# Pool-queue throttle on the row gathers of the expert-choice phase

A Trainium2 kernel in raw Bass, reviewed for correctness before it was run.

## The reference

~~~python
import numpy as np
import jax
import jax.numpy as jnp
def _softmax(x, axis=-1):
    return jax.nn.softmax(x, axis=axis)
def _gelu(x):
    return jax.nn.gelu(x, approximate=True)
def _silu(x):
    return jax.nn.silu(x)
def _sigmoid(x):
    return jax.nn.sigmoid(x)
def _layernorm(x, axis=-1, eps=1e-05):
    m = jnp.mean(x, axis=axis, keepdims=True)
    v = jnp.var(x, axis=axis, keepdims=True)
    return (x - m) / jnp.sqrt(v + eps)
def _scatter_add(tgt, idx, src, axis=0):
    return tgt.at[idx].add(src)
def _segment_sum(src, seg, n):
    return jax.ops.segment_sum(src, seg, n)
kernel_name = 'mk_audio_tower_d2_tok_audfeat512_r4_c8bde2'
def setup_inputs(seed: int=0):
    np.random.seed(seed)
    _w = jnp.asarray
    def _rec_inputs():
        import jax
        import jax.numpy as jnp
        _rk = jax.random.key(seed)
        x = 3.78913e-05 + 1.00016 * jax.random.normal(jax.random.fold_in(_rk, 1), (16, 750, 64), jnp.float32)
        return x
    x = _rec_inputs()
    def _L0_tok_setup():
        import jax, jax.numpy as jnp
        import numpy as np
        CONTEXT = 5
        DILATION = 1
        EPS = 1e-05
        key = jax.random.key(seed)
        k1, k2, k3 = jax.random.split(key, 3)
        B, T, D, O = (64, 500, 64, 128)
        x = jax.random.normal(k1, (B, T, D), dtype=jnp.float32)
        K = D * CONTEXT
        W = jax.random.normal(k2, (O, K), dtype=jnp.float32) / np.sqrt(K).astype(np.float32)
        b = jax.random.normal(k3, (O,), dtype=jnp.float32) * 0.01
        gamma = jnp.ones((O,), dtype=jnp.float32)
        beta = jnp.zeros((O,), dtype=jnp.float32)
        return {'x': x, 'W': W, 'b': b, 'gamma': gamma, 'beta': beta}
    _L0_tok_all = _L0_tok_setup()
    _L0_tok_in = {k: v for k, v in _L0_tok_all.items() if k in ('W', 'b', 'gamma', 'beta')}
    del _L0_tok_all
    def _L0_attn_setup():
        import jax, jax.numpy as jnp
        import numpy as np
        N, T, C = (8, 512, 128)
        key = jax.random.key(seed)
        ks = jax.random.split(key, 7)
        s = 1.0 / np.sqrt(C)
        return {'x': jax.random.normal(ks[0], (N, T, C), dtype=jnp.float32), 'Wg': jax.random.uniform(ks[1], (3 * C, C), jnp.float32, -s, s), 'bg': jax.random.uniform(ks[2], (3 * C,), jnp.float32, -s, s), 'Wlr': jax.random.uniform(ks[3], (1, C), jnp.float32, -s, s), 'blr': jax.random.uniform(ks[4], (1,), jnp.float32, -s, s), 'Wo': jax.random.uniform(ks[5], (C, C), jnp.float32, -s, s), 'bo': jax.random.uniform(ks[6], (C,), jnp.float32, -s, s)}
    _L0_attn_all = _L0_attn_setup()
    _L0_attn_in = {k: v for k, v in _L0_attn_all.items() if k in ('Wg', 'bg', 'Wlr', 'blr', 'Wo', 'bo')}
    del _L0_attn_all
    def _L0_ffn_setup():
        import jax, jax.numpy as jnp
        import numpy as np
        B, S, D = (8, 2048, 128)
        E, DFF = (16, 128)
        CAPACITY = 2
        key = jax.random.key(seed)
        ks = jax.random.split(key, 4)
        x = jax.random.normal(ks[0], (B, S, D), dtype=jnp.float32)
        gate_weight = jax.random.normal(ks[1], (D, E), dtype=jnp.float32) * 0.006
        w1 = jax.random.normal(ks[2], (E, D, DFF), dtype=jnp.float32) * 0.02
        b1 = jnp.zeros((E, DFF), dtype=jnp.float32)
        w2 = jax.random.normal(ks[3], (E, DFF, D), dtype=jnp.float32) * 0.02
        b2 = jnp.zeros((E, D), dtype=jnp.float32)
        return {'x': x, 'gate_weight': gate_weight, 'w1': w1, 'b1': b1, 'w2': w2, 'b2': b2}
    _L0_ffn_all = _L0_ffn_setup()
    _L0_ffn_in = {k: v for k, v in _L0_ffn_all.items() if k in ('gate_weight', 'w1', 'b1', 'w2', 'b2')}
    del _L0_ffn_all
    def _L1_attn_setup():
        import jax, jax.numpy as jnp
        import numpy as np
        import math
        EMBED = 128
        HEADS = 2
        HEAD_DIM = EMBED // HEADS
        EPS = 1e-05
        def layer_norm(x, g, b):
            mu = jnp.mean(x, axis=-1, keepdims=True)
            var = jnp.var(x, axis=-1, keepdims=True)
            return (x - mu) * jax.lax.rsqrt(var + EPS) * g + b
        key = jax.random.key(seed)
        ks = jax.random.split(key, 16)
        s = 0.02
        inp = {'text_embeds': jax.random.normal(ks[0], (128, 32, EMBED), jnp.float32), 'video_embeds': jax.random.normal(ks[1], (64, 12, EMBED), jnp.float32), 'ln1_g': jnp.ones((EMBED,), jnp.float32), 'ln1_b': jnp.zeros((EMBED,), jnp.float32), 'Wq': jax.random.normal(ks[2], (EMBED, EMBED), jnp.float32) * s, 'bq': jnp.zeros((EMBED,), jnp.float32), 'Wk': jax.random.normal(ks[3], (EMBED, EMBED), jnp.float32) * s, 'bk': jnp.zeros((EMBED,), jnp.float32), 'Wv': jax.random.normal(ks[4], (EMBED, EMBED), jnp.float32) * s, 'bv': jnp.zeros((EMBED,), jnp.float32), 'Wo': jax.random.normal(ks[5], (EMBED, EMBED), jnp.float32) * s, 'bo': jnp.zeros((EMBED,), jnp.float32), 'Wl': jax.random.normal(ks[6], (EMBED, EMBED), jnp.float32) * s, 'bl': jnp.zeros((EMBED,), jnp.float32), 'ln2_g': jnp.ones((EMBED,), jnp.float32), 'ln2_b': jnp.zeros((EMBED,), jnp.float32), 'ln3_g': jnp.ones((EMBED,), jnp.float32), 'ln3_b': jnp.zeros((EMBED,), jnp.float32)}
        return inp
    _L1_attn_all = _L1_attn_setup()
    _L1_attn_in = {k: v for k, v in _L1_attn_all.items() if k in ('video_embeds', 'ln1_g', 'ln1_b', 'Wq', 'bq', 'Wk', 'bk', 'Wv', 'bv', 'Wo', 'bo', 'Wl', 'bl', 'ln2_g', 'ln2_b', 'ln3_g', 'ln3_b')}
    del _L1_attn_all
    def _L1_ffn_setup():
        import jax, jax.numpy as jnp
        import numpy as np
        B, S, H, E, K = (8, 1024, 128, 8, 2)
        key = jax.random.key(seed)
        ks = jax.random.split(key, 7)
        s_h = 1.0 / np.sqrt(H)
        s_2h = 1.0 / np.sqrt(2 * H)
        return {'x': jax.random.normal(ks[0], (B, S, H), dtype=jnp.float32), 'gate_w': jax.random.uniform(ks[1], (H, E), minval=-s_h, maxval=s_h, dtype=jnp.float32), 'gate_b': jax.random.uniform(ks[2], (E,), minval=-s_h, maxval=s_h, dtype=jnp.float32), 'w1': jax.random.uniform(ks[3], (E, H, 2 * H), minval=-s_h, maxval=s_h, dtype=jnp.float32), 'b1': jax.random.uniform(ks[4], (E, 2 * H), minval=-s_h, maxval=s_h, dtype=jnp.float32), 'w2': jax.random.uniform(ks[5], (E, 2 * H, H), minval=-s_2h, maxval=s_2h, dtype=jnp.float32), 'b2': jax.random.uniform(ks[6], (E, H), minval=-s_2h, maxval=s_2h, dtype=jnp.float32)}
    _L1_ffn_all = _L1_ffn_setup()
    _L1_ffn_in = {k: v for k, v in _L1_ffn_all.items() if k in ('gate_w', 'gate_b', 'w1', 'b1', 'w2', 'b2')}
    del _L1_ffn_all
    return {'x': x, 'L0_tok_W': _L0_tok_in['W'], 'L0_tok_b': _L0_tok_in['b'], 'L0_tok_gamma': _L0_tok_in['gamma'], 'L0_tok_beta': _L0_tok_in['beta'], 'L0_attn_Wg': _L0_attn_in['Wg'], 'L0_attn_bg': _L0_attn_in['bg'], 'L0_attn_Wlr': _L0_attn_in['Wlr'], 'L0_attn_blr': _L0_attn_in['blr'], 'L0_attn_Wo': _L0_attn_in['Wo'], 'L0_attn_bo': _L0_attn_in['bo'], 'L0_ffn_gate_weight': _L0_ffn_in['gate_weight'], 'L0_ffn_w1': _L0_ffn_in['w1'], 'L0_ffn_b1': _L0_ffn_in['b1'], 'L0_ffn_w2': _L0_ffn_in['w2'], 'L0_ffn_b2': _L0_ffn_in['b2'], 'L1_attn_video_embeds': _L1_attn_in['video_embeds'], 'L1_attn_ln1_g': _L1_attn_in['ln1_g'], 'L1_attn_ln1_b': _L1_attn_in['ln1_b'], 'L1_attn_Wq': _L1_attn_in['Wq'], 'L1_attn_bq': _L1_attn_in['bq'], 'L1_attn_Wk': _L1_attn_in['Wk'], 'L1_attn_bk': _L1_attn_in['bk'], 'L1_attn_Wv': _L1_attn_in['Wv'], 'L1_attn_bv': _L1_attn_in['bv'], 'L1_attn_Wo': _L1_attn_in['Wo'], 'L1_attn_bo': _L1_attn_in['bo'], 'L1_attn_Wl': _L1_attn_in['Wl'], 'L1_attn_bl': _L1_attn_in['bl'], 'L1_attn_ln2_g': _L1_attn_in['ln2_g'], 'L1_attn_ln2_b': _L1_attn_in['ln2_b'], 'L1_attn_ln3_g': _L1_attn_in['ln3_g'], 'L1_attn_ln3_b': _L1_attn_in['ln3_b'], 'L1_ffn_gate_w': _L1_ffn_in['gate_w'], 'L1_ffn_gate_b': _L1_ffn_in['gate_b'], 'L1_ffn_w1': _L1_ffn_in['w1'], 'L1_ffn_b1': _L1_ffn_in['b1'], 'L1_ffn_w2': _L1_ffn_in['w2'], 'L1_ffn_b2': _L1_ffn_in['b2']}
def reference(x, L0_tok_W, L0_tok_b, L0_tok_gamma, L0_tok_beta, L0_attn_Wg, L0_attn_bg, L0_attn_Wlr, L0_attn_blr, L0_attn_Wo, L0_attn_bo, L0_ffn_gate_weight, L0_ffn_w1, L0_ffn_b1, L0_ffn_w2, L0_ffn_b2, L1_attn_video_embeds, L1_attn_ln1_g, L1_attn_ln1_b, L1_attn_Wq, L1_attn_bq, L1_attn_Wk, L1_attn_bk, L1_attn_Wv, L1_attn_bv, L1_attn_Wo, L1_attn_bo, L1_attn_Wl, L1_attn_bl, L1_attn_ln2_g, L1_attn_ln2_b, L1_attn_ln3_g, L1_attn_ln3_b, L1_ffn_gate_w, L1_ffn_gate_b, L1_ffn_w1, L1_ffn_b1, L1_ffn_w2, L1_ffn_b2):
    import jax
    import jax.numpy as jnp
    def _L0_tok_ref(x, W, b, gamma, beta):
        import jax, jax.numpy as jnp
        import numpy as np
        CONTEXT = 5
        DILATION = 1
        EPS = 1e-05
        B, T, D = x.shape
        new_T = T - DILATION * (CONTEXT - 1)
        win = jnp.concatenate([x[:, i * DILATION:i * DILATION + new_T, :] for i in range(CONTEXT)], axis=-1)
        y = jnp.einsum('btk,ok->bto', win, W) + b
        y = jax.nn.relu(y)
        mean = jnp.mean(y, axis=(0, 1))
        var = jnp.mean(jnp.square(y - mean), axis=(0, 1))
        y = (y - mean) * jax.lax.rsqrt(var + EPS) * gamma + beta
        return y
    def _L0_attn_ref(x, Wg, bg, Wlr, blr, Wo, bo):
        import jax, jax.numpy as jnp
        import numpy as np
        N, T, C = (8, 512, 128)
        g = x @ Wg.T + bg
        q, k, v = jnp.split(g, 3, axis=-1)
        lr = x @ Wlr.T + blr
        k = k / jnp.linalg.norm(k, axis=-1, keepdims=True)
        def step(S, kv_t):
            k_t, v_t = kv_t
            u_t = v_t - jnp.einsum('nc,ncd->nd', k_t, S)
            S = S + k_t[:, :, None] * u_t[:, None, :]
            return (S, u_t)
        S0 = jnp.zeros((x.shape[0], C, C), dtype=x.dtype)
        _, u = jax.lax.scan(step, S0, (k.transpose(1, 0, 2), v.transpose(1, 0, 2)))
        u = u.transpose(1, 0, 2)
        kv = jnp.einsum('ntk,ntv->nkv', k, lr * u)
        y = jnp.einsum('nsk,nkv->nsv', q, kv)
        return y @ Wo.T + bo
    def _L0_ffn_ref(x, gate_weight, w1, b1, w2, b2):
        import jax, jax.numpy as jnp
        import numpy as np
        B, S, D = (8, 2048, 128)
        E, DFF = (16, 128)
        CAPACITY = 2
        Bx, Sx, Dx = x.shape
        num_experts = gate_weight.shape[1]
        k = Sx // num_experts * CAPACITY
        logits = jnp.einsum('bsd,de->bse', x, gate_weight)
        affinity = jax.nn.softmax(logits, axis=-1).transpose(0, 2, 1)
        gating, index = jax.lax.top_k(affinity, k)
        x_in = jnp.take_along_axis(x[:, None, :, :], index[..., None], axis=2)
        h = jax.nn.gelu(jnp.einsum('bekd,edh->bekh', x_in, w1) + b1[None, :, None, :])
        x_e = jnp.einsum('bekh,ehd->bekd', h, w2) + b2[None, :, None, :]
        weighted = gating[..., None] * x_e
        out = jnp.zeros_like(x)
        idx_flat = index.reshape(Bx, num_experts * k)
        vals_flat = weighted.reshape(Bx, num_experts * k, Dx)
        out = out.at[jnp.arange(Bx)[:, None], idx_flat].add(vals_flat)
        return out
    def _L1_attn_ref(text_embeds, video_embeds, ln1_g, ln1_b, Wq, bq, Wk, bk, Wv, bv, Wo, bo, Wl, bl, ln2_g, ln2_b, ln3_g, ln3_b):
        import jax, jax.numpy as jnp
        import numpy as np
        import math
        EMBED = 128
        HEADS = 2
        HEAD_DIM = EMBED // HEADS
        EPS = 1e-05
        def layer_norm(x, g, b):
            mu = jnp.mean(x, axis=-1, keepdims=True)
            var = jnp.var(x, axis=-1, keepdims=True)
            return (x - mu) * jax.lax.rsqrt(var + EPS) * g + b
        t = layer_norm(text_embeds, ln1_g, ln1_b)
        vd = layer_norm(video_embeds, ln1_g, ln1_b)
        T, Nw, _ = t.shape
        V, Fr, _ = vd.shape
        q = (t @ Wq.T + bq).reshape(T, Nw, HEADS, HEAD_DIM)
        k = (vd @ Wk.T + bk).reshape(V, Fr, HEADS, HEAD_DIM)
        v = (vd @ Wv.T + bv).reshape(V, Fr, HEADS, HEAD_DIM)
        logits = jnp.einsum('avhd,bthd->abhvt', k, q) / math.sqrt(HEAD_DIM)
        weights = jax.nn.softmax(logits, axis=3)
        attn = jnp.einsum('avhd,abhvt->abhtd', v, weights)
        attn = attn.transpose(0, 1, 3, 2, 4).reshape(V, T, Nw, EMBED)
        attn = attn.mean(axis=0)
        o = attn @ Wo.T + bo
        o = layer_norm(o, ln2_g, ln2_b)
        lin = o @ Wl.T + bl
        out = layer_norm(o + lin, ln3_g, ln3_b)
        return out
    def _L1_ffn_ref(x, gate_w, gate_b, w1, b1, w2, b2):
        import jax, jax.numpy as jnp
        import numpy as np
        B, S, H, E, K = (8, 1024, 128, 8, 2)
        logits = jnp.einsum('bsh,he->bse', x, gate_w) + gate_b
        topk_vals, topk_idx = jax.lax.top_k(logits, K)
        topk_weights = jax.nn.softmax(topk_vals, axis=-1)
        mask = jax.nn.one_hot(topk_idx, E, dtype=topk_weights.dtype)
        weights = jnp.einsum('bske,bsk->bse', mask, topk_weights)
        h = jax.nn.relu(jnp.einsum('bsh,ehf->bsef', x, w1) + b1)
        expert_out = jnp.einsum('bsef,efh->bseh', h, w2) + b2
        return jnp.einsum('bseh,bse->bsh', expert_out, weights)
    h = _L0_tok_ref(x, L0_tok_W, L0_tok_b, L0_tok_gamma, L0_tok_beta)
    h = h + _L0_attn_ref(_layernorm(h, axis=-1), L0_attn_Wg, L0_attn_bg, L0_attn_Wlr, L0_attn_blr, L0_attn_Wo, L0_attn_bo)
    h = h + _L0_ffn_ref(_layernorm(h, axis=-1), L0_ffn_gate_weight, L0_ffn_w1, L0_ffn_b1, L0_ffn_w2, L0_ffn_b2)
    h = h + _L1_attn_ref(_layernorm(h, axis=-1), L1_attn_video_embeds, L1_attn_ln1_g, L1_attn_ln1_b, L1_attn_Wq, L1_attn_bq, L1_attn_Wk, L1_attn_bk, L1_attn_Wv, L1_attn_bv, L1_attn_Wo, L1_attn_bo, L1_attn_Wl, L1_attn_bl, L1_attn_ln2_g, L1_attn_ln2_b, L1_attn_ln3_g, L1_attn_ln3_b)
    h = h + _L1_ffn_ref(_layernorm(h, axis=-1), L1_ffn_gate_w, L1_ffn_gate_b, L1_ffn_w1, L1_ffn_b1, L1_ffn_w2, L1_ffn_b2)
    return h
_drawn_inputs = setup_inputs
def setup_inputs(seed=0):
    import zlib
    import numpy as np
    out = dict(_drawn_inputs(seed))
    spreads = {'L0_tok_gamma': (1.0, 0.2),
     'L0_tok_beta': (0.0, 0.1),
     'L0_ffn_b1': (0.0, 0.8),
     'L0_ffn_b2': (0.0, 0.8),
     'L1_attn_ln1_g': (1.0, 0.6),
     'L1_attn_ln1_b': (0.0, 0.402),
     'L1_attn_bq': (0.0, 0.8),
     'L1_attn_bk': (0.0, 0.8),
     'L1_attn_bv': (0.0, 0.1),
     'L1_attn_bo': (0.0, 0.1),
     'L1_attn_bl': (0.0, 0.1),
     'L1_attn_ln2_g': (1.0, 0.2),
     'L1_attn_ln2_b': (0.0, 0.1),
     'L1_attn_ln3_g': (1.0, 0.2),
     'L1_attn_ln3_b': (0.0, 0.1)}
    factors = {'L0_tok_b': 4.088,
     'L0_ffn_gate_weight': 8.0,
     'L0_ffn_w1': 8.0,
     'L0_ffn_w2': 8.0,
     'L1_attn_video_embeds': 7.487,
     'L1_attn_Wq': 8.0,
     'L1_attn_Wk': 8.0,
     'L1_attn_Wv': 2.88,
     'L1_ffn_gate_b': 3.655,
     'L1_ffn_b1': 8.0,
     'L1_ffn_b2': 5.737}
    for name, (base, spread) in spreads.items():
        noise = np.random.default_rng([zlib.crc32(name.encode()), seed]).standard_normal(out[name].shape)
        drawn = base * np.exp(spread * noise) if base else spread * noise
        out[name] = jnp.asarray(drawn.astype(out[name].dtype))
    for name, factor in factors.items():
        out[name] = (out[name] * factor).astype(out[name].dtype)
    return out
~~~

## The kernel before

This version passed the check below.

Parts that the change does not touch are left out, as marked.

~~~python
from contextlib import ExitStack
import numpy as np
import concourse.bass as bass
from concourse import mybir
ALU = mybir.AluOpType
ACT = mybir.ActivationFunctionType
F32 = mybir.dt.float32
BF16 = mybir.dt.bfloat16
AX_X = mybir.AxisListType.X
P = 128
B = 16
T_IN = 750
CTX = 5
T = T_IN - CTX + 1
C = 128
NC = 6
LAST = T - (NC - 1) * P
TP = NC * P
NCH = B * NC
PAIRS = B // 2
HALF_T = T // 2
EVEN = ((0, HALF_T + 1), (HALF_T + 1, HALF_T - 1))
GC = 3
GW = GC * P
HALF = P // 2
LEVELS = (2, 4, 8, 16, 32, 64)
NL = len(LEVELS)
E0 = 16
CAP = T // E0 * 2
E1 = 8
NV = 64
FR = 12
NFREE = (384, T - 384)
EPS = 1e-5
# ... lines 35 to 38 left out
def phase_scope(nc, k):
# ... lines 40 to 42 left out
    def sb(name, shape, dt=F32):
        return stack.enter_context(nc.sbuf_tensor(name, shape, dt))
    def sem(name):
        taken.append(stack.enter_context(nc.semaphore(name)))
# ... lines 47 to 52 left out
def conv_phase(nc, k):
    stack, sb, sem = phase_scope(nc, k)
    with stack:
# ... lines 56 to 58 left out
        RING = 3
# ... lines 60 to 321 left out
def delta_phase(nc, k):
    stack, sb, sem = phase_scope(nc, k)
    with stack:
        BS = 16
        BIG = 2 * BS
        NB = P // BS
        HB = NB // 2 * 12
        INV = 2 * (BS - 2) + 1
# ... lines 330 to 338 left out
        NT = sb("NT", [P, 12, P])
        D = sb("D", [P, 12, P])
        DT = sb("DT", [P, 12, P])
        W = sb("W", [P, 12, HALF])
        R = sb("R", [P, 2, P])
# ... lines 344 to 347 left out
        UU = sb("UU", [P, 2, 2 * P])
        S = sb("S", [P, 2, P])
        kvs = sb("kvs", [P, 2, P])
        PT = sb("PT", [P, 2, P + 1])
        M = sb("M", [P, 2, P])
# ... lines 353 to 362 left out
        LV = NL + 1
# ... lines 364 to 373 left out
        UP = 2 * (NC - 1)
# ... lines 375 to 787 left out
class ExpertOrder:
    TILES = 2 * E0 * CAP // P
    BATCHES = 6
    def __init__(self):
        half = (self.TILES + 1) // 2
        self.batch = []
        for g in range(self.BATCHES):
            lows = [t for t in (2 * g, 2 * g + 1) if t < half - 1]
            highs = [t for t in (half - 1 + 2 * g, half + 2 * g) if t < self.TILES]
            self.batch.append((lows, highs))
    def count(self, g):
        return len(self.batch[g][0]) + len(self.batch[g][1])
    def batch_of(self, tile):
# ... lines 801 to 862 left out
def expert_choice_phase(nc, k):
    stack, sb, sem = phase_scope(nc, k)
    with stack:
        F32R = mybir.dt.float32r
        HB = B // 2
        order = ExpertOrder()
        units = order.units()
        TILES = order.TILES
        HT = TILES * PAIRS // 2
        SEL = 5
        rounds = (CAP + 7) // 8
        EW = 2 * CAP
        TW = T + 2
        PIECES = order.pieces()
        nt = NormTranspose(nc, k, "r_", sb, sem)
        yT = [sb(f"x_yT{q}", [P, 2 * NC * P * 2]) for q in range(2)]
        aff = yT[0][:, 0:NC * B * E0].rearrange("p (c m) -> p c m", c=NC)
        z = yT[0][:, NC * B * E0:].rearrange("p (m e) -> p m e", e=E0)
        zs = sb("zs", [P, 3, NCH])
        sel = sb("x_sel", [P, SEL, TW], F32R)
        AF = (yT[1][:, 0:T], sb("x_af", [P, T])[:, :])
        HP = PAIRS // 2
        HCH = NCH // 2
        PICKS = 3 * rounds - 1
        FIRST_PICKS = 15
        places = sb("places", [P, rounds * 8], mybir.dt.uint32)
        pack = sb("pack", [P, 2, 2, rounds * 8])
        listed = sb("listed", [HT, 2, P])
        base = sb("x_base", [P, 2 * HT])
        iota = sb("iota", [P, TW])
        place = sb("place", [P, 2 * HT])
        rowf = sb("rowf", [P, HT])
        rowu = sb("rowu", [P, 2 * HT], mybir.dt.uint32)
        gates = sb("gates", [P, 2 * HT])
        xg = sb("xg", [P, order.BATCHES * 4, C])
        xgT = sb("xgT", [P, TILES, P])
        hid = sb("hid", [P, 4, EW])
        yh = sb("x_yh", [P, 8, C], F32R)
        yl = sb("x_yl", [P, 8, C], F32R)
        oT = sb("x_oT", [P, TW])
        lg_ps, lg_free, chain, expd = (sem(x) for x in ("lg_ps", "lg_free", "sm_chain", "sm_exp"))
        af_ps, af_ready, picked, packed = (sem(x) for x in ("af_ps", "af_ready", "picked", "packed"))
        kept = [sem(f"xs_kept{g}") for g in range(4)]
        tables, listed_out, listed_in = sem("g_tables"), [sem("lo0"), sem("lo1")], [sem("li0"), sem("li1")]
        row_ps, row_moved, row_ready = sem("row_ps"), sem("row_moved"), sem("row_ready")
        got = [sem(f"got{g}") for g in range(order.BATCHES)]
        t_ps, t_moved, hid_ps, hid_ready, o_ps, o_ready = (
            sem(x) for x in ("g_t_ps", "g_t_moved", "g_hid_ps", "g_hid_ready", "g_o_ps", "g_o_ready"))
        y_ps, y_high, y_low, chosen, spread, sum_moved, b_ps, h_added, counted = (
            sem(x) for x in ("g_y_ps", "g_y_high", "g_y_low", "g_chosen", "g_spread", "g_sum_moved", "g_b_ps",
                             "gh_added", "g_counted"))
        xs_b = k.xs.rearrange("(b t) d -> b t d", t=T)
        flat = xgT[:].rearrange("p t s -> p (t s)").rearrange("p (b n) -> p b n", b=2)
        def expert_major(p):
            return yT[p % 2][:, 0:2 * E0 * CAP].rearrange("p (b n) -> p b n", b=2)
        def turned_tiles(p, g):
            return range(4 * g, min(4 * g + 4, TILES))
        def column(p, tile):
            return p * TILES + tile
        def chunk(i, g, j):
            return (i * 2 + g // 2) * NC + (g % 2) * GC + j
        with nc.Block() as block:
            @block.sync
            def _(sp):
                sp.dma_start(base[:], k.expert_base).then_inc(tables, 16)
                sp.dma_start(iota[:], k.token_iota.partition_broadcast(P)).then_inc(tables, 16)
                for i in range(PAIRS):
                    for g in range(4):
                        b = i * 2 + g // 2
                        sp.wait_ge(nt.normed, i * 4 + (g + 1))
                        if g % 2 == 0:
                            sp.dma_start(xs_b[b, 0:GW, :].rearrange("(j p) d -> p j d", p=P),
                                         nt.xl[:, g]).then_inc(kept[g], 16)
                        else:
                            sp.dma_start(xs_b[b, GW:GW + 2 * P, :].rearrange("(j p) d -> p j d", p=P),
                                         nt.xl[:, g, 0:2, :]).then_inc(kept[g], 16)
                            sp.dma_start(xs_b[b, T - LAST:T, :], nt.xl[0:LAST, g, 2, :]).then_inc(kept[g], 16)
                for hf in range(2):
                    sp.wait_ge(packed, hf + 1)
                    sp.dma_start(k.lists[hf].rearrange("a (p k) -> p a k", k=CAP),
                                 pack[:, hf, :, 0:CAP]).then_inc(listed_out[hf], 16)
                    sp.wait_ge(listed_out[hf], 16)
                    if hf:
                        sp.wait_ge(row_ps, hf)
                    sp.dma_start(listed[:], k.lists[hf].rearrange("a (t s) -> t a s", s=P)).then_inc(listed_in[hf], 16)
            @block.vector
            def _(dve):
                for i in range(HP):
                    for g in range(4):
                        if i:
                            dve.wait_ge(nt.turned, (i - 1) * 4 + (g + 1))
                            dve.wait_ge(kept[g], i * 16 * (1 + g % 2))
                        for j in range(GC):
                            at = chunk(i, g, j)
                            last = nc.vector.tensor_scalar(
                                nt.xl[:, g, j, :], k.h[:, at // NC, at % NC, :], k.rstd[:, at:at + 1],
                                k.mean[:, at:at + 1], ALU.mult, ALU.add)
                        last.then_inc(nt.normed, 1)
                def softmax(hf):
                    part = z[:, hf * HCH:(hf + 1) * HCH, :]
                    top, total, inv = (zs[:, q, hf * HCH:(hf + 1) * HCH] for q in range(3))
                    dve.wait_ge(lg_free, HP * (hf + 1) + 1)
                    nc.vector.tensor_reduce(top, part, AX_X, ALU.max).then_inc(chain, 1)
                    dve.wait_ge(chain, 5 * hf + 1)
                    nc.vector.tensor_tensor(part, part, top[:, :, None].to_broadcast([P, HCH, E0]),
                                            ALU.subtract).then_inc(chain, 1)
                    dve.wait_ge(expd, hf + 1)
                    nc.vector.tensor_reduce(total, part, AX_X, ALU.add).then_inc(chain, 1)
                    dve.wait_ge(chain, 5 * hf + 3)
                    nc.vector.reciprocal(inv, total).then_inc(chain, 1)
                    dve.wait_ge(chain, 5 * hf + 4)
                    nc.vector.tensor_tensor(
                        aff.rearrange("p c (b e) -> p b c e", e=E0)[:, hf * HB:(hf + 1) * HB],
                        part.rearrange("p (b c) e -> p b c e", c=NC),
                        inv.rearrange("p (b c) -> p b c", c=NC)[:, :, :, None].to_broadcast([P, HB, NC, E0]),
                        ALU.mult).then_inc(chain, 1)
                def pick(hf, n):
                    r, step = divmod(n, 3)
                    best = pack[:, hf, 1, r * 8:(r + 1) * 8]
                    if n == 0:
                        dve.wait_ge(af_ready, hf + 1)
                    if hf or n:
                        dve.wait_ge(picked, hf * PICKS + n)
                    if step == 0:
                        nc.vector.max(best, AF[hf]).then_inc(picked, 1)
                    elif step == 1:
                        nc.vector.max_index(places[:, r * 8:(r + 1) * 8], best, AF[hf]).then_inc(picked, 1)
                    else:
                        nc.vector.match_replace(AF[hf], best, AF[hf], -1.0).then_inc(picked, 1)
                    if n == PICKS - 1:
                        dve.wait_ge(picked, (hf + 1) * PICKS)
                        nc.vector.tensor_copy(pack[:, hf, 0, :], places[:, :]).then_inc(packed, 1)
                        dve.wait_ge(packed, hf + 1)
                softmax(0)
                for n in range(PICKS):
                    pick(0, n)
                softmax(1)
                for n in range(FIRST_PICKS):
                    pick(1, n)
                dve.wait_ge(tables, 32)
                dve.wait_ge(row_moved, 1)
                for p, kind, x in units:
                    if kind == "turned":
                        dve.wait_ge(y_high, order.tiles_until(p * order.BATCHES + x + 1))
                        if (p, x) == (HP, 0):
                            dve.wait_ge(row_moved, 2)
                        for tile in turned_tiles(p, x):
                            col = column(p, tile)
                            if col >= 8:
                                dve.wait_ge(spread, order.spreads(col - 7))
                            nc.vector.scalar_tensor_tensor(
                                out=yl[:, col % 8, :], in0=k.ps[:, 1 + x % 2, (tile % 4) * P:(tile % 4 + 1) * P],
                                scalar=gates[:, col:col + 1], in1=yh[:, col % 8, :].bitcast(F32),
                                op0=ALU.mult, op1=ALU.subtract).then_inc(y_low, 1)
                        for tile in turned_tiles(p, x):
                            col = column(p, tile)
                            if col >= SEL:
                                dve.wait_ge(spread, order.spreads(col - SEL + 1))
                            nc.vector.tensor_scalar(sel[:, col % SEL, :], iota[:, :], place[:, col:col + 1], None,
                                                    ALU.is_equal).then_inc(chosen, 1)
                            if col % 2 == 0 and FIRST_PICKS + col // 2 < PICKS:
                                pick(1, FIRST_PICKS + col // 2)
                    elif kind == "added":
                        par, s = x
                        b = 2 * p + par
                        dve.wait_ge(b_ps, 2 * b + s + 1)
                        bank = k.ps[:, 7, 0:GW].rearrange("p (c d) -> p c d", d=C)
                        if s == 0:
                            hh = k.h[:, b, 0:GC, :]
                            nc.vector.tensor_tensor(hh, hh, bank, ALU.add).then_inc(h_added, 1)
                        else:
                            hh = k.h[:, b, GC:NC - 1, :]
                            nc.vector.tensor_tensor(hh, hh, bank[:, 0:GC - 1, :], ALU.add)
                            hh = k.h[0:LAST, b, NC - 1, :]
                            nc.vector.tensor_tensor(hh, hh, bank[0:LAST, GC - 1, :], ALU.add).then_inc(h_added, 1)
                        dve.wait_ge(h_added, 2 * b + s + 1)
                        for c in range(GC * s, GC * s + GC):
                            last = nc.vector.bn_stats(k.st[:, b * NC + c, :], k.h[:, b, c, :])
                        last.then_inc(counted, 1)
                dve.wait_ge(counted, 2 * B)
            @block.gpsimd
            def _(pool):
                def rows_of(hf):
                    pool.wait_ge(row_moved, hf + 1)
                    if hf == 0:
                        pool.wait_ge(tables, 32)
                    nc.gpsimd.tensor_tensor(rowf[:, :], place[:, hf * HT:(hf + 1) * HT],
                                            base[:, hf * HT:(hf + 1) * HT], ALU.add).then_inc(row_ready, 1)
                    pool.wait_ge(row_ready, 2 * hf + 1)
                    nc.gpsimd.tensor_copy(rowu[:, hf * HT:(hf + 1) * HT], rowf[:, :]).then_inc(row_ready, 1)
                    pool.wait_ge(row_ready, 2 * hf + 2)
                for p in range(PAIRS):
                    if p % HP == 0:
                        for g in range(4):
                            pool.wait_ge(kept[g], 16 * (1 + g % 2) * (p + HP))
                        rows_of(p // HP)
                    for g in range(order.BATCHES):
                        if p:
                            pool.wait_ge(t_ps, (p - 1) * order.BATCHES + g + 1)
                        lows, highs = order.batch[g]
                        for j, tile in enumerate(lows + highs):
                            col = column(p, tile)
                            nc.gpsimd.indirect_dma_start(
                                out=xg[:, 4 * g + j, :], out_offset=None, in_=k.xs,
                                in_offset=bass.IndirectOffsetOnAxis(ap=rowu[:, col:col + 1], axis=0),
                            ).then_inc(got[g], 16)
                        pool.wait_ge(got[g], 16 * order.count(g) * (p + 1))
            @block.scalar
            def _(act):
                def normed(i, g):
                    act.wait_ge(nt.turned, (i - 1) * 4 + (g + 1))
                    act.wait_ge(kept[g], i * 16 * (1 + g % 2))
                    for j in range(GC):
                        at = chunk(i, g, j)
                        last = nc.scalar.activation(nt.xl[:, g, j, :], k.h[:, at // NC, at % NC, :], ACT.Identity,
                                                    bias=k.mean[:, at:at + 1], scale=k.rstd[:, at:at + 1])
                    last.then_inc(nt.normed, 1)
                def logits(i):
                    act.wait_ge(lg_ps, i + 1)
                    nc.scalar.activation(z[:, i * 12:(i + 1) * 12, :],
                                         k.ps[:, 4, 0:12 * E0].rearrange("p (m e) -> p m e", e=E0),
                                         ACT.Copy).then_inc(lg_free, 1)
                def exponent(hf):
                    act.wait_ge(chain, 5 * hf + 2)
                    part = z[:, hf * HCH:(hf + 1) * HCH, :]
                    nc.scalar.activation(part, part, ACT.Exp).then_inc(expd, 1)
                def affinities(hf):
                    act.wait_ge(af_ps, hf + 1)
                    nc.scalar.activation(AF[hf], k.psf[:, 5 * 512:5 * 512 + T], ACT.Copy).then_inc(af_ready, 1)
                act.sem_inc(lg_free, 1)
                for i in range(PAIRS):
                    nt.scalar(act, i)
                    ahead = HP <= i + 1 < PAIRS
                    if ahead:
                        normed(i + 1, 0)
                    logits(i)
                    if ahead:
                        normed(i + 1, 1)
                    if i == HP - 1:
                        exponent(0)
                    if ahead:
                        normed(i + 1, 2)
                        normed(i + 1, 3)
                    if i == HP - 1:
                        affinities(0)
                def move_rows(hf):
                    act.wait_ge(row_ps, hf + 1)
                    nc.scalar.activation(gates[:, hf * HT:(hf + 1) * HT], k.ps[:, 7, P:P + HT], ACT.Copy)
                    nc.scalar.activation(place[:, hf * HT:(hf + 1) * HT], k.ps[:, 7, 0:HT],
                                         ACT.Copy).then_inc(row_moved, 1)
                exponent(1)
                move_rows(0)
                affinities(1)
                for p, kind, x in units:
                    if kind == "rows":
                        move_rows(x)
                    elif kind == "gathered":
                        act.wait_ge(t_ps, p * order.BATCHES + x + 1)
                        lows, highs = order.batch[x]
                        nc.scalar.activation(xgT[:, lows[0]:lows[-1] + 1, :],
                                             k.ps[:, 0, 0:len(lows) * P].rearrange("p (t s) -> p t s", s=P), ACT.Copy)
                        nc.scalar.activation(xgT[:, highs[0]:highs[-1] + 1, :],
                                             k.ps[:, 0, len(lows) * P:order.count(x) * P].rearrange(
                                                 "p (t s) -> p t s", s=P), ACT.Copy).then_inc(t_moved, 1)
                    elif kind == "hidden":
                        n = p * E0 + x
                        act.wait_ge(hid_ps, n + 1)
                        if n >= 4:
                            act.wait_ge(o_ps, n - 3)
                        nc.scalar.activation(hid[:, n % 4, :], k.ps[:, 3, 0:EW],
                                             ACT.Gelu_apprx_tanh, bias=k.b1_0[:, x:x + 1]).then_inc(hid_ready, 1)
                    elif kind == "output":
                        n = p * E0 + x
                        act.wait_ge(o_ps, n + 1)
                        if p == 1 and x == 0:
                            act.wait_ge(packed, 1)
                        if p >= 2 and x == 0:
                            act.wait_ge(y_ps, (p - 1) * order.BATCHES)
                        nc.scalar.activation(expert_major(p)[:, :, x * CAP:(x + 1) * CAP],
                                             k.ps[:, 4, 0:EW].rearrange(
                                                 "p (b n) -> p b n", b=2),
                                             ACT.Identity, bias=k.b2_0[:, x:x + 1]).then_inc(o_ready, 1)
                    elif kind == "turned":
                        act.wait_ge(y_ps, p * order.BATCHES + x + 1)
                        for tile in turned_tiles(p, x):
                            col = column(p, tile)
                            if col >= 8:
                                act.wait_ge(spread, order.spreads(col - 7))
                            nc.scalar.activation(yh[:, col % 8, :], k.ps[:, 1 + x % 2, (tile % 4) * P:(tile % 4 + 1) * P],
                                                 ACT.Copy, scale=gates[:, col:col + 1]).then_inc(y_high, 1)
                    elif kind == "spread":
                        tile, par, lo, hi = PIECES[x]
                        b = 2 * p + par
                        if hi + tile * P == (par + 1) * E0 * CAP:
                            act.wait_ge(spread, p * len(PIECES) + x + 1)
                            if b:
                                act.wait_ge(b_ps, 2 * b)
                            nc.scalar.activation(oT[:, :].rearrange("p (s n) -> p s n", s=2), k.ps[:, 5:7, 0:TW // 2],
                                                 ACT.Copy).then_inc(sum_moved, 1)
            @block.tensor
            def _(pe):
                def affinities(hf):
                    pe.wait_ge(chain, 5 * hf + 5)
                    if hf:
                        pe.wait_ge(af_ready, hf)
                    for c in range(NC):
                        n = rows(c)
                        last = nc.tensor.transpose(k.psf[:, 5 * 512 + c * P:5 * 512 + c * P + n],
                                                   aff[0:n, c, hf * P:(hf + 1) * P], k.ident[0:n, 0:n])
                    last.then_inc(af_ps, 1)
                for i in range(PAIRS):
                    if i == HP:
                        affinities(0)
                    nt.tensor(pe, i)
                    pe.wait_ge(lg_free, i + 1)
                    for m in range(12):
                        if m % GC == 0:
                            pe.wait_ge(nt.moved, i * 4 + (m // GC + 1))
                        par, c = m // NC, m % NC
                        last = nc.tensor.matmul(k.ps[:, 4, m * E0:m * E0 + P], nt.xT[:, par, c * P:(c + 1) * P],
                                                k.gate0[:, :], start=True, stop=True)
                    last.then_inc(lg_ps, 1)
                def turn_rows(hf):
                    pe.wait_ge(listed_in[hf], 16)
                    if hf:
                        pe.wait_ge(row_moved, hf)
                        pe.wait_ge(h_added, 2 * (2 * 2) + 2)
                    for a in range(2):
                        last = nc.tensor.transpose(k.ps[:, 7, a * P:a * P + HT], listed[:, a, :],
                                                   k.ident[0:HT, 0:HT])
                    last.then_inc(row_ps, 1)
                turn_rows(0)
                affinities(1)
                pe.wait_ge(af_ready, 2)
                for p, kind, x in units:
                    if kind == "rows":
                        turn_rows(x)
                    elif kind == "gathered":
                        n = p * order.BATCHES + x
                        pe.wait_ge(got[x], 16 * order.count(x) * (p + 1))
                        if n:
                            pe.wait_ge(t_moved, n)
                        for j in range(order.count(x)):
                            last = nc.tensor.transpose(k.ps[:, 0, j * P:(j + 1) * P], xg[:, 4 * x + j, :], k.ident[:, :])
                        last.then_inc(t_ps, 1)
                    elif kind == "hidden":
                        n = p * E0 + x
                        pe.wait_ge(t_moved, p * order.BATCHES + order.batches_for(x))
                        if n:
                            pe.wait_ge(hid_ready, n)
                        nc.tensor.matmul(k.ps[:, 3, 0:EW].rearrange("p (b n) -> p b n", b=2),
                                         k.w1_0[:, x, :], flat[:, :, x * CAP:(x + 1) * CAP],
                                         start=True, stop=True).then_inc(hid_ps, 1)
                    elif kind == "output":
                        n = p * E0 + x
                        pe.wait_ge(hid_ready, n + 1)
                        if n:
                            pe.wait_ge(o_ready, n)
                        nc.tensor.matmul(k.ps[:, 4, 0:EW], k.w2_0[:, x, :],
                                         hid[:, n % 4, :], start=True, stop=True).then_inc(o_ps, 1)
                    elif kind == "turned":
                        tiles = turned_tiles(p, x)
                        pe.wait_ge(o_ready, p * E0 + max(order.experts_for(t) for t in tiles))
                        n = p * order.BATCHES + x
                        if n >= 2:
                            pe.wait_ge(y_low, order.tiles_until(n - 1))
                        y = yT[p % 2]
                        for t in tiles:
                            last = nc.tensor.transpose(k.ps[:, 1 + x % 2, (t % 4) * P:(t % 4 + 1) * P],
                                                       y[:, t * P:(t + 1) * P], k.ident[:, :])
                        last.then_inc(y_ps, 1)
                    elif kind == "spread":
                        tile, par, lo, hi = PIECES[x]
                        col, b = column(p, tile), 2 * p + par
                        begins = lo + tile * P == par * E0 * CAP
                        ends = hi + tile * P == (par + 1) * E0 * CAP
                        pe.wait_ge(y_low, col + 1)
                        pe.wait_ge(chosen, col + 1)
                        if begins and b:
                            pe.wait_ge(sum_moved, b)
                        for y in (yh, yl):
                            for s in range(2):
                                last = nc.tensor.matmul(
                                    k.ps[:, 5 + s, 0:TW // 2], y[lo:hi, col % 8, :],
                                    sel[lo:hi, col % SEL, s * (TW // 2):(s + 1) * (TW // 2)],
                                    start=begins and y is yh, stop=ends and y is yl)
                        last.then_inc(spread, 1)
                    elif kind == "added":
                        par, s = x
                        b = 2 * p + par
                        pe.wait_ge(sum_moved, b + 1)
                        if b or s:
                            pe.wait_ge(h_added, 2 * b + s)
                        if (b, s) in ((0, 0), (5, 0)):
                            pe.wait_ge(row_moved, 1 if b == 0 else 2)
                        for j in range(GC):
                            n = rows(GC * s + j)
                            o = (GC * s + j) * P
                            last = nc.tensor.transpose(k.ps[0:n, 7, j * P:(j + 1) * P], oT[:, o:o + n], k.ident[:, :])
                        last.then_inc(b_ps, 1)
def video_phase(nc, k):
    stack, sb, sem = phase_scope(nc, k)
    with stack:
        st = sb("vst", [P, NC, 6])
        mv = sb("vmv", [P, NC, 2])
        r1 = sb("vr1", [P, NC])
        r2 = sb("vr2", [P, NC])
# ... lines 1270 to 1330 left out
def attention_phase(nc, k):
    stack, sb, sem = phase_scope(nc, k)
    with stack:
# ... lines 1334 to 1350 left out
        ST = 2 * NC
        FB = FR // 3
# ... lines 1353 to 1535 left out
class TailOrder:
    PROLOGUE = [("turn_o", 0, 0), ("turn_o", 1, 0), ("lin", 0, 0), ("lin", 1, 0), ("turn_x", 0, 0), ("turn_x", 1, 0),
                ("logits", 0, 0)]
    BY_VECTOR = ("lin", "logits", "bias")
# ... lines 1540 to 1577 left out
def tail_phase(nc, k):
    stack, sb, sem = phase_scope(nc, k)
    with stack:
        F32R = mybir.dt.float32r
        order = TailOrder()
        PRO = len(order.PROLOGUE)
# ... lines 1584 to 1606 left out
        U = 2 * E1
        SMALL, RANKS, RANKED = 10, 18, 12
        ROOT = (2, 3, 1)
# ... lines 1610 to 1948 left out
def audio_tower(nc, a, out):
    k = Ctx()
    with ExitStack() as ctx:
        def sb(name, shape, dt=F32):
            return ctx.enter_context(nc.sbuf_tensor(name, shape, dt))
        k.out = out
        k.xT = a["xT"]
        k.ps = ctx.enter_context(nc.psum_tensor("banks", [P, 8, 512], F32))[:]
# ... lines 1957 to 1962 left out
        k.w_in = ctx.enter_context(nc.semaphore("w_in"))
        k.rest_in = ctx.enter_context(nc.semaphore("rest_in"))
        k.stored = ctx.enter_context(nc.semaphore("stored"))
        k.norm_chain, k.norm_rooted = (
            ctx.enter_context(nc.semaphore(x)) for x in ("norm_chain", "norm_rooted"))
# ... lines 1968 to 2037 left out
        k.xs = nc.dram_tensor("xs", (B * T, C), F32, kind="Internal").ap()
        k.blocks = nc.dram_tensor("blocks", (2, 4, 12, 32, 32), F32, kind="Internal").ap()
        k.lists = nc.dram_tensor("lists", (2, 2, E0 * (B // 2) * CAP), F32, kind="Internal").ap()
# ... lines 2041 to 2046 left out
        with ExitStack() as att:
            k.big = att.enter_context(nc.sbuf_tensor("o_all", [P, B, NC, C], F32))
# ... lines 2049 to 2069 left out
def kernel(**inputs):
# ... lines 2071 to 2099 left out
    aps = {n: nc.dram_tensor(f"in_{n}", v.shape, mybir.dt.from_np(v.dtype), kind="ExternalInput").ap()
           for n, v in lay.items()}
    out = nc.dram_tensor("out", (B, T, C), F32, kind="ExternalOutput").ap()
# ... lines 2103 to 2106 left out
~~~

## The change

The Pool engine gathers 128-row token tiles from `k.xs` into `xg`, in six batches per pair of sequences, and TensorE transposes each batch once its gathers have landed. The change lets Pool move on to the next batch when all but one of the current batch's gathers have been counted, so that generating the next descriptors overlaps the tail of the last transfer. TensorE keeps its own wait for the complete batch, so data readiness is still decided there.

~~~diff
--- before.py
+++ after.py
@@ -1065,9 +1065,9 @@
                             nc.gpsimd.indirect_dma_start(
                                 out=xg[:, 4 * g + j, :], out_offset=None, in_=k.xs,
                                 in_offset=bass.IndirectOffsetOnAxis(ap=rowu[:, col:col + 1], axis=0),
                             ).then_inc(got[g], 16)
-                        pool.wait_ge(got[g], 16 * order.count(g) * (p + 1))
+                        pool.wait_ge(got[g], 16 * (order.count(g) * (p + 1) - 1))
             @block.scalar
             def _(act):
                 def normed(i, g):
                     act.wait_ge(nt.turned, (i - 1) * 4 + (g + 1))
~~~

## The check

The check is the build for the chip, then a run in the instruction-level simulator with its race detector on. The run must end, and the outputs must be finite and agree with the reference within bounds. The ways it can end:

A. it passes
B. a data race: two accesses to the same memory (SBUF, PSUM or DRAM) that nothing orders, a PSUM bank conflict among them
C. a semaphore race: a wait that different increments can meet, or an increment or clear that is not ordered with a wait and can change what the wait sees
D. deadlock or hang: instructions wait on each other for ever, whether the build finds the cycle, the simulator stops, or the run times out
E. NaN or inf turns up in an output or on the way
F. wrong values: finite, but they differ from the reference by more than the check allows
G. a read of memory that was never written or still holds another tile's data, or an access out of bounds
H. the build refuses the kernel: no space, an operand or instruction that the hardware rules do not allow, or a check of the builder such as low-precision accumulation
I. the chip stops the program with an error

## The review, before the run

**Counts.** `CAP = 746 // 16 * 2 = 92`, so `TILES = 2*16*92/128 = 23` and `half = 12`. Batches 0 to 4 hold two lows and two highs, so count 4. Batch 5 holds low 10 and highs 21 and 22, so count 3. The total is 23, as required. Each gather adds 16 to `got[g]`, so after trip p the semaphore stands at 64(p+1), or 48(p+1) for g = 5. The new Pool wait asks for 64(p+1) - 16, or 48(p+1) - 16. It is always reachable, so there is no deadlock.

**xg, read after write.** TensorE reads `xg[:, 4 * x + j, :]` after `pe.wait_ge(got[x], 16 * order.count(x) * (p + 1))`. That is the full count and is unchanged. Only all gathers of the trip together can meet it. Safe.

**xg, reuse.** Before trip p writes slot group g again, Pool waits `t_ps` for `(p - 1) * order.BATCHES + g + 1`. That increment sits on the last transpose of the batch, which follows the full `got` wait. The old gathers have therefore landed and been read. The looser wait does not weaken this.

**got[g] across trips.** Trip p+1's increments are issued after the same `t_ps` wait, so TensorE has already consumed trip p's full count. No increment of a later trip can fill an earlier wait.

**rowu.** `rows_of(1)` writes columns HT to 2·HT. A straggler from trip 3 reads columns below 4·23 = 92 = HT, so the two are disjoint. `rowf` is read only by the Pool copy, whose completion is waited on through `row_ready`. Safe.

**k.xs.** The `kept[g]` waits stand ahead of the first gather of each half: 64 or 128 at p = 0, and 128 or 256 at p = 4. They are unchanged.

**End of the phase.** Pool may leave with one gather of the last batch uncounted, but TensorE waits for its full count before finishing. Shapes, dtypes, PSUM banks and numerics are untouched.

**The Pool wait itself.** This place deserves the least trust. In trip 0, batch 0, four gathers are issued back to back, and each adds 16 to `got[0]`. Nothing orders their completions.

The old wait at 64 needed all four, so it had one meaning. The new wait at 48 can be met by gathers {0,1,2}, {0,1,3}, {0,2,3} or {1,2,3}. On the chip, 48 can even be made of partial engine counts from all four. The Trainium skill's DMA page says that a semaphore shared by DMAs in flight can reach a threshold through a later DMA's early completions, and that issue order on one queue does not order completion.

For g = 5 the wait is at 32 of 48, again two of three. Every trip repeats the pattern: at p = 1, g = 0 the base is 64 and the wait is 112 of 128.

The remaining waits on DMA semaphores in this phase sit at the end of a complete group: `tables` at 32, `kept[g]` at multiples of 16 or 32, and `listed_out` and `listed_in` one per half. This is now the only one in the shown code that falls inside a set of unordered increments.

No memory access depends on which gathers met the wait, because TensorE and `t_ps` carry the real ordering. The outputs would be right. A detector that checks semaphores as well as memory should still reject a wait that different increments can meet, and the fourth increment is not ordered with it. The way out is a detector that treats gathers on one Pool queue as completing in order. The threshold would then name the first three, and the kernel would pass.

Chances: A 27%, B 3%, C 66%, D 1%, E 0%, F 1%, G 1%, H 1%, I 0%.

Forecast: C.

## The result

The version failed with a semaphore race.

~~~text
SemaphoreRace: Pool (I-7564) waits for semaphore $189 got0 >= 48, which can be met by Pool (I-7552) (incremented it to 16), Pool (I-7555) (incremented it to 32), Pool (I-7558) (incremented it to 48) and also by Pool (I-7555) (incremented it to 32), Pool (I-7558) (incremented it to 48), Pool (I-7561) (incremented it to 64): on hardware the wait may pass after either.
~~~

## The repair

A later version passed the same check. Against the failing version:

~~~diff
--- before.py
+++ after.py
@@ -900,18 +900,19 @@
         yh = sb("x_yh", [P, 8, C], F32R)
         yl = sb("x_yl", [P, 8, C], F32R)
         oT = sb("x_oT", [P, TW])
         lg_ps, lg_free, chain, expd = (sem(x) for x in ("lg_ps", "lg_free", "sm_chain", "sm_exp"))
         af_ps, af_ready, picked, packed = (sem(x) for x in ("af_ps", "af_ready", "picked", "packed"))
         kept = [sem(f"xs_kept{g}") for g in range(4)]
         tables, listed_out, listed_in = sem("g_tables"), [sem("lo0"), sem("lo1")], [sem("li0"), sem("li1")]
         row_ps, row_moved, row_ready = sem("row_ps"), sem("row_moved"), sem("row_ready")
         got = [sem(f"got{g}") for g in range(order.BATCHES)]
+        got_last = [sem(f"got_last{g}") for g in range(order.BATCHES)]
         t_ps, t_moved, hid_ps, hid_ready, o_ps, o_ready = (
             sem(x) for x in ("g_t_ps", "g_t_moved", "g_hid_ps", "g_hid_ready", "g_o_ps", "g_o_ready"))
         y_ps, y_high, y_low, chosen, spread, sum_moved, b_ps, h_added, counted = (
             sem(x) for x in ("g_y_ps", "g_y_high", "g_y_low", "g_chosen", "g_spread", "g_sum_moved", "g_b_ps",
                              "gh_added", "g_counted"))
         xs_b = k.xs.rearrange("(b t) d -> b t d", t=T)
         flat = xgT[:].rearrange("p t s -> p (t s)").rearrange("p (b n) -> p b n", b=2)
         def expert_major(p):
             return yT[p % 2][:, 0:2 * E0 * CAP].rearrange("p (b n) -> p b n", b=2)
@@ -1059,20 +1060,20 @@
                     for g in range(order.BATCHES):
                         if p:
                             pool.wait_ge(t_ps, (p - 1) * order.BATCHES + g + 1)
                         lows, highs = order.batch[g]
                         for j, tile in enumerate(lows + highs):
                             col = column(p, tile)
                             nc.gpsimd.indirect_dma_start(
                                 out=xg[:, 4 * g + j, :], out_offset=None, in_=k.xs,
                                 in_offset=bass.IndirectOffsetOnAxis(ap=rowu[:, col:col + 1], axis=0),
-                            ).then_inc(got[g], 16)
-                        pool.wait_ge(got[g], 16 * (order.count(g) * (p + 1) - 1))
+                            ).then_inc(got_last[g] if j + 1 == order.count(g) else got[g], 16)
+                        pool.wait_ge(got[g], 16 * (order.count(g) - 1) * (p + 1))
             @block.scalar
             def _(act):
                 def normed(i, g):
                     act.wait_ge(nt.turned, (i - 1) * 4 + (g + 1))
                     act.wait_ge(kept[g], i * 16 * (1 + g % 2))
                     for j in range(GC):
                         at = chunk(i, g, j)
                         last = nc.scalar.activation(nt.xl[:, g, j, :], k.h[:, at // NC, at % NC, :], ACT.Identity,
                                                     bias=k.mean[:, at:at + 1], scale=k.rstd[:, at:at + 1])
@@ -1193,19 +1194,20 @@
                     last.then_inc(row_ps, 1)
                 turn_rows(0)
                 affinities(1)
                 pe.wait_ge(af_ready, 2)
                 for p, kind, x in units:
                     if kind == "rows":
                         turn_rows(x)
                     elif kind == "gathered":
                         n = p * order.BATCHES + x
-                        pe.wait_ge(got[x], 16 * order.count(x) * (p + 1))
+                        pe.wait_ge(got[x], 16 * (order.count(x) - 1) * (p + 1))
+                        pe.wait_ge(got_last[x], 16 * (p + 1))
                         if n:
                             pe.wait_ge(t_moved, n)
                         for j in range(order.count(x)):
                             last = nc.tensor.transpose(k.ps[:, 0, j * P:(j + 1) * P], xg[:, 4 * x + j, :], k.ident[:, :])
                         last.then_inc(t_ps, 1)
                     elif kind == "hidden":
                         n = p * E0 + x
                         pe.wait_ge(t_moved, p * order.BATCHES + order.batches_for(x))
                         if n:
~~~

## Which parts matter

Each of these was run through the same check:

- only the part of the repair at lines 909 to 909 (from `t_ps, t_moved, hid_ps, hid_ready, o_ps, o_ready = (`) of the failing version: failed with a semaphore race, as before
- the repair without its part at lines 1068 to 1069 (from `).then_inc(got[g], 16)`) of the failing version: failed with a semaphore race, as before
- the repair without its part at lines 1202 to 1202 (from `pe.wait_ge(got[x], 16 * order.count(x) * (p + 1))`) of the failing version: deadlocked ("DeadlockException: Deadlock detected! / simulate(): machine quiescent with 37 timeline(s) still parked — deadlock: /   core 0 I-24932: parked on DeviceAcquire { device: Engine { engine: Activation, component: WAIT_STAGE }, role: OTHER, parts: DeviceParts { mask: 65535, mode: 0 } }")

## Why

**The fault.** In each trip p and batch g, Pool issues `order.count(g)` gathers. Each ends in `.then_inc(got[g], 16)`, and nothing orders their completions. The changed line is `pool.wait_ge(got[g], 16 * (order.count(g) * (p + 1) - 1))`. It asks for one gather fewer than the batch has.

With `CAP` = 92 there are 23 tiles, and batch 0 holds four. In trip 0, `got[0]` starts at zero, so the threshold is 16 * (4 * 1 - 1) = 48 while the four gathers bring 64.

The tool message is this case. The semaphore `got0` climbs 16, 32, 48, 64 through I-7552, I-7555, I-7558 and I-7561. These are the four gathers of trip 0, batch 0, since the count begins at zero. The wait I-7564 asks for 48. The first three can meet it, and so can the last three. Passing the wait therefore does not tell Pool which gathers have landed.

By the same arithmetic every batch of every trip has this defect, for example 112 out of 128 at p = 1, g = 0, and 32 out of 48 at p = 0, g = 5. Only the first is reported.

**What the repair does.** The last gather of a batch now increments `got_last[g]`, and the others keep `got[g]`. Pool waits for `16 * (order.count(g) - 1) * (p + 1)`. For batch 0 that is 48 of 48 in trip 0 and 96 of 96 in trip 1. The threshold again closes a complete set, so only one set of increments can meet it.

Pool can still run ahead of one gather per batch, but it is now a fixed one. This is a cure and not a silenced check: the wait has gained a definite meaning. TensorE now waits on both semaphores, so it still sees the whole batch before its transposes.

**What the partial runs decide.**

- The declaration at line 909 alone changes nothing, and the race stays. It only provides the semaphores.
- Without lines 1068 to 1069, Pool still puts all four gathers on `got[g]` and waits at 48. The race stays, so the Pool lines are needed to remove it.
- Without line 1202 the kernel deadlocks, because TensorE keeps the full-count wait on a semaphore that now receives one increment fewer. That line does not act on Pool's ambiguous wait. It has to follow the new split.

The deadlock can be traced in code order. In TensorE's first "gathered" unit of pair 0 (for batch 0), `pe.wait_ge(got[x], 16 * order.count(x) * (p + 1))` asks for 64. It stands before the transposes that increment `t_ps`. Pool's trip 0 brings `got[0]` to 48 only. Pool's trip 1 then has the `t_ps` wait for 1 before the gathers that would raise `got[0]` further. TensorE waits for Pool's trip 1, and Pool waits for TensorE's transposes.

**A smaller repair.** Putting back `pool.wait_ge(got[g], 16 * order.count(g) * (p + 1))` restores the version before, which passed.

**Not settled.** The two Pool lines were not run apart. Dropping Pool's wait altogether was not run. Which wait the parked Activation instruction I-24932 belongs to is not shown, nor is why the message lists two sets out of the possible four.

## On a chip

Nothing shown points to wrong data on a chip. TensorE reads `xg` only after the full count in the failing version, and `t_ps` orders every reuse of a slot, so Pool's ambiguous wait governs only how early Pool moves on; this rests on the code. The ambiguity itself is real: the Trainium skill's DMA page says that DMAs sharing a semaphore can meet a threshold through a later one's early engine completions, so code that relied on this wait for particular data could read stale bytes.

## The review in hindsight

The forecast was C, and the cause was right. The deciding step was counting the batch's gathers against the new threshold and listing who could meet it: "The new wait at 48 can be met by gathers {0,1,2}, {0,1,3}, {0,2,3} or {1,2,3}." The tool printed the first and last of these sets for `got0 >= 48`, in the trip and batch the review worked out.

The review also kept the data question apart from the semaphore question. It closed `xg`, `rowu`, `k.xs` and the end of the phase by the lines that order them, and so did not drift to B or G.

The 27% left for A rested on a stated condition, a checker that takes gathers on one Pool queue as completing in order. The message shows that this checker does not. No real flaw shows in the argument.

## What to carry to other kernels

When a wait on a DMA semaphore is loosened, count the increments that can be outstanding at that point. A threshold that falls inside a set of DMAs that nothing orders can be met in several ways, and here it was rejected although no memory access depends on it. To let one transfer stay in flight, give it its own semaphore, so that each wait closes a complete set, and check that no increment of a later trip can fill an earlier wait on either semaphore. Then change every other waiter on the old semaphore, and check that every reader of the data waits on the new one too: here the TensorE wait left at the full count turned the race into a deadlock.
